# A change to a kernel

A Trainium2 kernel in raw Bass for eight cores. Each change is traced through the code before it is run; then its result is given, and at the end why.

## The inputs

From the reference program:

~~~python
kernel_name = 'mk_seq_postln_d1_jaxref_2048_55da3d'
~~~

The reference program's inputs, by name, type and shape, before any split over the cores:

~~~text
L0_attn_hidden_states: float32 [2, 8192, 2048]
L0_attn_wq_a: float32 [1536, 2048]
L0_attn_q_norm_w: float32 [1536]
L0_attn_wq_b: float32 [3072, 1536]
L0_attn_wkv_a: float32 [576, 2048]
L0_attn_kv_norm_w: float32 [512]
L0_attn_wkv_b: float32 [4096, 512]
L0_attn_wo: float32 [2048, 2048]
L0_ffn_w_gate: int8 [2048, 8192]
L0_ffn_w_up: int8 [2048, 8192]
L0_ffn_w_down: int8 [8192, 2048]
L0_ffn_s_gate: float32 [8192]
L0_ffn_s_up: float32 [8192]
L0_ffn_s_down: float32 [2048]
~~~

## The kernel

This version passes the check below. Parts that the changes do not touch are left out, as marked.

~~~python
import contextlib
import numpy as np
import ml_dtypes
import concourse.bass as bass
import concourse.mybir as mybir
from concourse.bass_utils import run_bass_kernel_spmd
F32 = mybir.dt.float32
BF16 = mybir.dt.bfloat16
I8 = mybir.dt.int8
AF = mybir.ActivationFunctionType
ALU = mybir.AluOpType
AX = mybir.AxisListType
P = 128
B = 2
S = 8192
T = 2048
H = 2048
NH = 16
QL = 1536
KVL = 512
DN = 128
DR = 64
DV = 128
DQ = DN + DR
INTER = 8192
SCALE = float(1.0 / np.sqrt(DQ))
RMS_EPS = 1e-6
LN_EPS = 1e-5
B_OFF = 50.0
N_CORES = 8
NKS = S // P
NQT = T // P
class Tensors:
    pass
class Pool:
    def __init__(self, nc):
        self.nc = nc
        self.stack = contextlib.ExitStack()
    def sb(self, name, shape, dtype):
        return self.stack.enter_context(self.nc.sbuf_tensor(name, shape, dtype))
    def ps(self, name, shape, dtype):
        return self.stack.enter_context(self.nc.psum_tensor(name, shape, dtype))
    def free(self):
        self.stack.close()
@contextlib.contextmanager
def fresh_semaphores(nc):
    before = nc.snapshot_sems()
    yield
    nc.clear_and_free_semaphores(nc.allocated_since(before))
    nc.all_engine_barrier()
def turn(n, slots):
    return 16 * (n // slots + 1)
def declare(nc):
    d = Tensors()
    def given(name, shape, dtype):
        return nc.dram_tensor(name, shape, dtype, kind="ExternalInput").ap()
    def spilled(name, shape, dtype):
        return nc.dram_tensor(name, shape, dtype, kind="Internal").ap()
# ... lines 59 to 73 left out
    d.sd = given("sd", [1, H], F32)
    d.cosk = given("cosk", [P, NKS, 32], BF16)
    d.sink = given("sink", [P, NKS, 32], BF16)
    d.cosq = given("cosq", [P, NQT, NH, 32], F32)
    d.sinq = given("sinq", [P, NQT, NH, 32], F32)
    d.ident = given("ident", [P, P], F32)
    d.qfn = spilled("qfn_sp", [NH, P, T], BF16)
    d.qfp = spilled("qfp_sp", [NQT, DR, NH, P], BF16)
    d.ao = spilled("attn_sp", [NH, P, T], BF16)
    d.h1 = spilled("h1_sp", [NQT, P, H], F32)
    d.h1t = spilled("h1t_sp", [NQT, P, H], BF16)
    d.out = nc.dram_tensor("out", [T, H], F32, kind="ExternalOutput").ap()
    return d
def constants(nc, d, keep):
# ... lines 88 to 94 left out
    s_ident = nc.alloc_semaphore("k_ident")
    s_load = nc.alloc_semaphore("k_load")
    def pool(g):
        g.dma_start(k.ident[:], d.ident).then_inc(s_ident, 16)
        g.wait_ge(s_ident, 16)
    def sync(s):
        s.dma_start(k.sg[:], d.sg).then_inc(s_load, 16)
        s.dma_start(k.su[:], d.su).then_inc(s_load, 16)
        s.wait_ge(s_load, 32)
    def dve(v):
        v.memset(k.eps_r[:], RMS_EPS)
        v.memset(k.eps_l[:], LN_EPS)
        v.memset(k.onesr_f[:], 1.0)
# ... lines 108 to 112 left out
def stage_q_lora(nc, d, k, q_lora):
# ... lines 114 to 126 left out
    x_ld = [nc.alloc_semaphore(f"b_x_ld{i}") for i in range(3)]
    w_ld = nc.alloc_semaphore("b_w_ld")
    n_ld = nc.alloc_semaphore("b_n_ld")
    n_mm = nc.alloc_semaphore("b_n_mm")
    n_cp = nc.alloc_semaphore("b_n_cp")
    xtr = nc.alloc_semaphore("b_xtr")
    xcp = nc.alloc_semaphore("b_xcp")
    qlm = nc.alloc_semaphore("b_qlm")
    qcp = nc.alloc_semaphore("b_qcp")
    s_add = nc.alloc_semaphore("b_s_add")
    rstd = nc.alloc_semaphore("b_rstd")
    scl = nc.alloc_semaphore("b_scl")
    qtok = nc.alloc_semaphore("b_qtok")
    qtr = nc.alloc_semaphore("b_qtr")
    qev = nc.alloc_semaphore("b_qev")
    def pool(g):
        g.dma_start(wqa[:], d.wqa.rearrange("a p b -> p a b")).then_inc(w_ld, 16)
        for i in range(NQT):
            if i >= 3:
                g.wait_ge(xtr, i - 2)
            g.dma_start(xw[i % 3][:], d.xo[i * P:(i + 1) * P, :]).then_inc(x_ld[i % 3], 16)
    def sync(s):
        s.dma_start(qnw_row[:], d.qnw).then_inc(n_ld, 16)
    def pe(t):
        def x_transpose(i):
            t.wait_ge(x_ld[i % 3], turn(i, 3))
            if i >= 2:
                t.wait_ge(xcp, i - 1)
            for c in range(16):
                mm = t.transpose(trx_ps[i % 2][:, c * P:(c + 1) * P],
                                 xw[i % 3][:, c * P:(c + 1) * P], k.ident[:])
            mm.then_inc(xtr, 1)
        def q_transpose(i):
            t.wait_ge(qtok, i + 1)
            if i >= 1:
                t.wait_ge(qev, i)
            for j in range(12):
                mm = t.transpose(trb_ps[:, j * P:(j + 1) * P],
                                 qltok[i % 2][:, j * P:(j + 1) * P], k.ident[:])
            mm.then_inc(qtr, 1)
        t.wait_ge(n_ld, 16)
        for seg in range(3):
            if seg >= 1:
                t.wait_ge(n_cp, seg)
            t.matmul(ql_ps[0][:], k.onesr_f[:], qnw_row[0:1, seg * 512:(seg + 1) * 512],
                     start=True, stop=True).then_inc(n_mm, 1)
        t.wait_ge(w_ld, 16)
        x_transpose(0)
# ... lines 175 to 193 left out
    def act(sc):
        for i in range(NQT):
            for seg in range(3):
                n = 3 * i + seg
                sc.wait_ge(qlm, n + 1)
                if i >= 2 and seg == 0:
                    sc.wait_ge(qtok, i - 1)
                if i >= 1 and seg == 0:
                    sc.wait_ge(scl, i)
                sc.copy(qltmp[i % 2][:, seg * 512:(seg + 1) * 512], ql_ps[n % 2][:])
                if n >= 1:
                    sc.wait_ge(qcp, n)
                sc.activation(sqj[:], ql_ps[n % 2][:], AF.Square,
                              accum_out=stat[:, seg:seg + 1]).then_inc(qcp, 1)
            sc.wait_ge(qcp, 3 * i + 3)
            sc.activation(stat[:, 3:4], stat[:, 0:1], AF.Identity,
                          bias=stat[:, 1:2]).then_inc(s_add, 1)
            sc.wait_ge(s_add, 3 * i + 1)
            sc.activation(stat[:, 4:5], stat[:, 3:4], AF.Identity,
                          bias=stat[:, 2:3]).then_inc(s_add, 1)
            sc.wait_ge(s_add, 3 * i + 2)
            sc.activation(stat[:, 5:6], stat[:, 4:5], AF.Ln,
                          bias=k.eps_r[:, 0:1], scale=1.0 / QL).then_inc(s_add, 1)
            sc.wait_ge(s_add, 3 * i + 3)
            sc.activation(stat[:, 6:7], stat[:, 5:6], AF.Exp, scale=-0.5).then_inc(rstd, 1)
    def dve(v):
        def x_copy(i):
            v.wait_ge(xtr, i + 1)
            if i >= 3:
                v.wait_ge(qlm, 3 * (i - 2))
            v.tensor_copy(xT[i % 3][:],
                          trx_ps[i % 2].ap().rearrange("p (c f) -> p c f", c=16)).then_inc(xcp, 1)
        def q_copy(i):
            v.wait_ge(qtr, i + 1)
            v.tensor_copy(q_lora[:, :, i * P:(i + 1) * P],
                          trb_ps.ap().rearrange("p (j f) -> p j f", j=12)).then_inc(qev, 1)
# ... lines 230 to 257 left out
def stage_q_heads(nc, d, k, q_lora):
# ... lines 259 to 265 left out
    sinq = [m.sb(f"sinq{i}", [P, NH, 32], F32) for i in range(2)]
    rope = [m.sb(f"p_rope{i}", [P, NH, 32], F32) for i in range(4)]
    qn_ps = [m.ps(f"qn_ps{i}", [P, 512], F32) for i in range(2)]
    qp_ps = [m.ps(f"qp_ps{i}", [P, NH * DR], F32) for i in range(2)]
    trp_ps = m.ps("trp_ps", [DR, NH * P], BF16)
    wp_ld = nc.alloc_semaphore("p_wp_ld")
    wn_ld = [nc.alloc_semaphore(f"p_wn_ld{i}") for i in range(2)]
    tab_ld = [nc.alloc_semaphore(f"p_tab_ld{i}") for i in range(2)]
    qn_st = [nc.alloc_semaphore(f"p_qn_st{i}") for i in range(2)]
    qp_st = [nc.alloc_semaphore(f"p_qp_st{i}") for i in range(2)]
    qnm = nc.alloc_semaphore("p_qnm")
    qne = nc.alloc_semaphore("p_qne")
    qpm = nc.alloc_semaphore("p_qpm")
    r_a = nc.alloc_semaphore("p_r_a")
    r_b = nc.alloc_semaphore("p_r_b")
    r_c = nc.alloc_semaphore("p_r_c")
    ptr = nc.alloc_semaphore("p_ptr")
    pev = nc.alloc_semaphore("p_pev")
    def pool(g):
        g.dma_start(wqbp[:], d.wqbp).then_inc(wp_ld, 16)
        for h in range(NH):
            if h >= 2:
                g.wait_ge(qnm, 4 * (h - 1))
            g.dma_start(wqbn[h % 2][:], d.wqbn[h]).then_inc(wn_ld[h % 2], 16)
    def sync(s):
        for h in range(NH):
            s.wait_ge(qne, 4 * (h + 1))
            s.dma_start(d.qfn[h], qfnb[h % 2][:]).then_inc(qn_st[h % 2], 16)
        s.dma_start(cosq[0][:], d.cosq[:, 0, :, :]).then_inc(tab_ld[0], 16)
        s.dma_start(sinq[0][:], d.sinq[:, 0, :, :]).then_inc(tab_ld[0], 16)
        for i in range(NQT):
# ... lines 297 to 302 left out
            s.wait_ge(pev, i + 1)
            s.dma_start(d.qfp[i], qfpst[i % 2].ap().rearrange(
                "p (nh f) -> p nh f", nh=NH)).then_inc(qp_st[i % 2], 16)
        for b in range(2):
# ... lines 307 to 338 left out
    def act(sc):
        for h in range(NH):
            if h >= 2:
                sc.wait_ge(qn_st[h % 2], turn(h - 2, 2))
            for w in range(4):
                n = 4 * h + w
                sc.wait_ge(qnm, n + 1)
                sc.copy(qfnb[h % 2][:, w * 512:(w + 1) * 512], qn_ps[n % 2][:]).then_inc(qne, 1)
    def dve(v):
        for i in range(NQT):
# ... lines 349 to 356 left out
            cos, sin = cosq[i % 2][:], sinq[i % 2][:]
            v.tensor_tensor(rope[0][:], pe_in[:, :, 0, :], cos, ALU.mult)
            v.tensor_tensor(rope[1][:], pe_in[:, :, 1, :], sin, ALU.mult).then_inc(r_a, 1)
            v.tensor_tensor(rope[2][:], pe_in[:, :, 0, :], sin, ALU.mult)
            v.tensor_tensor(rope[3][:], pe_in[:, :, 1, :], cos, ALU.mult).then_inc(r_b, 1)
            v.wait_ge(r_a, i + 1)
            v.tensor_sub(q_out[:, :, 0, :], rope[0][:], rope[1][:])
            v.wait_ge(r_b, i + 1)
            v.tensor_add(q_out[:, :, 1, :], rope[2][:], rope[3][:]).then_inc(r_c, 1)
            v.wait_ge(ptr, i + 1)
            if i >= 2:
# ... lines 368 to 376 left out
def stage_kv(nc, d, k, kv_c, k_pe):
# ... lines 378 to 380 left out
    wkva = m.sb("wkva_sb", [P, 16, 576], BF16)
    cosk = m.sb("cosk_sb", [P, NKS, 32], BF16)
    sink = m.sb("sink_sb", [P, NKS, 32], BF16)
    xw = [m.sb(f"xw{i}", [P, H], BF16) for i in range(3)]
    xT = [m.sb(f"xT{i}", [P, 16, P], BF16) for i in range(3)]
    kvtok = [m.sb(f"kvtok{i}", [P, KVL], BF16) for i in range(2)]
    kpet = [m.sb(f"kpet{i}", [P, DR], BF16) for i in range(2)]
    tmpf = m.sb("tmpf", [P, KVL], F32)
    rope = [m.sb(f"rope{i}", [P, 32], F32) for i in range(4)]
    stat = m.sb("stat", [P, 4], F32)
    sqj = m.sb("sqj", [P, 512], BF16)
    kv_ps = [m.ps(f"kv_ps{i}", [P, 576], F32) for i in range(2)]
    tr_ps = [m.ps(f"tr_ps{i}", [P, 2048], BF16) for i in range(2)]
    x_ld = [nc.alloc_semaphore(f"a_x_ld{i}") for i in range(3)]
    w_ld = nc.alloc_semaphore("a_w_ld")
    n_ld = nc.alloc_semaphore("a_n_ld")
    n_mm = nc.alloc_semaphore("a_n_mm")
    n_cp = nc.alloc_semaphore("a_n_cp")
    xtr = nc.alloc_semaphore("a_xtr")
    xcp = nc.alloc_semaphore("a_xcp")
    ttr = nc.alloc_semaphore("a_ttr")
    tcp = nc.alloc_semaphore("a_tcp")
    kvm = nc.alloc_semaphore("a_kvm")
    sqd = nc.alloc_semaphore("a_sqd")
    lnd = nc.alloc_semaphore("a_lnd")
    rstd = nc.alloc_semaphore("a_rstd")
    scl = nc.alloc_semaphore("a_scl")
    r_b = nc.alloc_semaphore("a_r_b")
    tok = nc.alloc_semaphore("a_tok")
    order = [("x", 0), ("x", 1)]
    for i in range(NKS):
        if i + 2 < NKS:
            order.append(("x", i + 2))
        if i >= 1:
            order.append(("t", i - 1))
    order.append(("t", NKS - 1))
    place = {what: n for n, what in enumerate(order)}
    def pool(g):
        g.dma_start(wkva[:], d.wkva.rearrange("a p b -> p a b")).then_inc(w_ld, 16)
        for i in range(NKS):
            if i >= 3:
                g.wait_ge(xtr, i - 2)
            g.dma_start(xw[i % 3][:], d.xf[i * P:(i + 1) * P, :]).then_inc(x_ld[i % 3], 16)
    def sync(s):
        s.dma_start(cosk[:], d.cosk).then_inc(n_ld, 16)
        s.dma_start(sink[:], d.sink).then_inc(n_ld, 16)
        s.dma_start(kvw_row[:], d.kvnw).then_inc(n_ld, 16)
    def pe(t):
        def half_free(n):
            if n >= 2:
                kind, i = order[n - 2]
                t.wait_ge(xcp if kind == "x" else tcp, i + 1)
        def x_transpose(i):
            n = place["x", i]
            t.wait_ge(x_ld[i % 3], turn(i, 3))
            half_free(n)
            for c in range(16):
                mm = t.transpose(tr_ps[n % 2][:, c * P:(c + 1) * P],
                                 xw[i % 3][:, c * P:(c + 1) * P], k.ident[:])
            mm.then_inc(xtr, 1)
        def kv_transpose(i):
            n = place["t", i]
            t.wait_ge(tok, i + 1)
            half_free(n)
            for j in range(4):
                t.transpose(tr_ps[n % 2][:, j * P:(j + 1) * P],
                            kvtok[i % 2][:, j * P:(j + 1) * P], k.ident[:])
            t.transpose(tr_ps[n % 2][0:DR, 4 * P:5 * P], kpet[i % 2][:],
                        k.ident[:]).then_inc(ttr, 1)
        t.wait_ge(n_ld, 48)
        t.matmul(kv_ps[0][:, 0:512], k.onesr_f[:], kvw_row[0:1, :],
                 start=True, stop=True).then_inc(n_mm, 1)
        t.wait_ge(w_ld, 16)
        x_transpose(0)
        x_transpose(1)
        for i in range(NKS):
            if i + 2 < NKS:
                x_transpose(i + 2)
            t.wait_ge(xcp, i + 1)
            if i == 0:
                t.wait_ge(n_cp, 1)
            if i >= 2:
                t.wait_ge(sqd, i - 1)
                t.wait_ge(r_b, i - 1)
            for c in range(16):
                t.matmul(kv_ps[i % 2][:, 0:512], xT[i % 3][:, c, :], wkva[:, c, 0:512],
                         start=(c == 0), stop=(c == 15))
            for c in range(16):
                mm = t.matmul(kv_ps[i % 2][:, 512:576], xT[i % 3][:, c, :],
                              wkva[:, c, 512:576], start=(c == 0), stop=(c == 15))
            mm.then_inc(kvm, 1)
            if i >= 1:
                kv_transpose(i - 1)
        kv_transpose(NKS - 1)
    def act(sc):
        def x_copy(i):
            sc.wait_ge(xtr, i + 1)
            if i >= 3:
                sc.wait_ge(kvm, i - 2)
            sc.copy(xT[i % 3][:], tr_ps[place["x", i] % 2].ap().rearrange(
                "p (c f) -> p c f", c=16)).then_inc(xcp, 1)
        x_copy(0)
        x_copy(1)
        for i in range(NKS):
            if i + 2 < NKS:
                x_copy(i + 2)
            sc.wait_ge(kvm, i + 1)
            if i >= 1:
                sc.wait_ge(scl, i)
            sc.activation(sqj[:], kv_ps[i % 2][:, 0:512], AF.Square,
                          accum_out=stat[:, 0:1]).then_inc(sqd, 1)
            sc.wait_ge(sqd, i + 1)
            sc.activation(stat[:, 1:2], stat[:, 0:1], AF.Ln,
                          bias=k.eps_r[:, 0:1], scale=1.0 / KVL).then_inc(lnd, 1)
            sc.wait_ge(lnd, i + 1)
            sc.activation(stat[:, 2:3], stat[:, 1:2], AF.Exp, scale=-0.5).then_inc(rstd, 1)
    def dve(v):
        def kv_copy(i):
            half = tr_ps[place["t", i] % 2]
            at = i * P
            v.wait_ge(ttr, i + 1)
            v.tensor_copy(kv_c[:, :, at:at + P],
                          half.ap()[:, 0:512].rearrange("p (j f) -> p j f", j=4))
            v.tensor_copy(k_pe[0:DR, at:at + P], half.ap()[0:DR, 4 * P:5 * P])
            v.tensor_copy(k_pe[DR:P, at:at + P], half.ap()[0:DR, 4 * P:5 * P]).then_inc(tcp, 1)
        v.wait_ge(n_mm, 1)
        v.tensor_copy(kvw_bc[:], kv_ps[0][:, 0:512]).then_inc(n_cp, 1)
        for i in range(NKS):
            if i >= 1:
                kv_copy(i - 1)
            v.wait_ge(rstd, i + 1)
            if i == 0:
                v.wait_ge(n_ld, 48)
                v.wait_ge(n_cp, 1)
            if i >= 1:
                v.wait_ge(tok, i)
            if i >= 2:
                v.wait_ge(ttr, i - 1)
            v.tensor_scalar(tmpf[:], kv_ps[i % 2][:, 0:512], stat[:, 2:3], None,
                            ALU.mult).then_inc(scl, 1)
            pe_in = kv_ps[i % 2].ap()[:, 512:576].rearrange("p (d two) -> p two d", two=2)
            k_out = kpet[i % 2].ap().rearrange("p (d two) -> p two d", two=2)
            cos, sin = cosk[:, i, :], sink[:, i, :]
            v.tensor_tensor(rope[0][:], pe_in[:, 0, :], cos, ALU.mult)
            v.tensor_tensor(rope[1][:], pe_in[:, 1, :], sin, ALU.mult)
            v.tensor_tensor(rope[2][:], pe_in[:, 0, :], sin, ALU.mult)
            v.tensor_tensor(rope[3][:], pe_in[:, 1, :], cos, ALU.mult).then_inc(r_b, 1)
            v.wait_ge(scl, i + 1)
            v.tensor_tensor(kvtok[i % 2][:], tmpf[:], kvw_bc[:], ALU.mult)
            v.wait_ge(r_b, i + 1)
            v.tensor_sub(k_out[:, 0, :], rope[0][:], rope[1][:])
            v.tensor_add(k_out[:, 1, :], rope[2][:], rope[3][:]).then_inc(tok, 1)
        kv_copy(NKS - 1)
    pool(nc.gpsimd)
    sync(nc.sync)
    pe(nc.tensor)
    act(nc.scalar)
    dve(nc.vector)
    nc.all_engine_barrier()
    m.free()
BEHIND = {
    2: (("kf", 0), ("kf", 1)),
    6: (("sum", 1),),
    18: (("kf", 2), ("kf", 3)),
    34: (("nk", 0), ("kf", 4), ("kf", 5)),
    50: (("kf", 6), ("kf", 7)),
    66: (("vv", 0), ("vv", 1)),
    70: (("sum", 0),),
    82: (("nk", 1), ("vv", 2), ("vv", 3)),
    98: (("nq", 0), ("vv", 4), ("vv", 5)),
    114: (("row", 0), ("vv", 6), ("vv", 7)),
    122: (("bias", 0),),
}
AHEAD = (
    ("np", 0), ("np", 1), ("kf", 0), ("kf", 1), ("kf", 2), ("kf", 3), ("nk", 0),
    ("kf", 4), ("kf", 5), ("kf", 6), ("kf", 7), ("nk", 1), ("vv", 0), ("vv", 1), ("vv", 2),
    ("vv", 3), ("nq", 0), ("vv", 4), ("vv", 5), ("row", 0), ("vv", 6), ("vv", 7), ("bias", 0),
)
NST = 2 * NKS
RING = 3
def tasks_behind(h, n):
    out = []
    for kind, i in BEHIND.get(n, ()):
        if kind == "sum":
            if i == 0 or h >= 1:
                out.append((kind, h - i, i))
        elif h + 1 < NH:
            out.append((kind, h + 1, i))
    return out
def ring_turns():
    uses = [(kind, 0, i) for kind, i in AHEAD]
    for h in range(NH):
        for n in range(NST):
            uses.append(("s", h, n))
            uses += tasks_behind(h, n)
    uses.append(("sum", NH - 1, 1))
    return {use: r for r, use in enumerate(uses)}
def stage_attention(nc, d, k, kv_c, k_pe):
    HF = T // 2
    m = Pool(nc)
    kf = [m.sb(f"kf{i}", [P, S], BF16) for i in range(2)]
    vt = [m.sb(f"V{i}", [P, NKS, DV], BF16) for i in range(2)]
    qfn = [m.sb(f"qfn{i}", [P, T], BF16) for i in range(2)]
    qfp = [m.sb(f"qfp{i}", [P, T], BF16) for i in range(2)]
    at = m.sb("at_sb", [P, 6, HF], BF16)
    lac = m.sb("lac_sb", [P, 2 * HF], F32)
    lsum = m.sb("lsum_sb", [P, HF], F32)
    avs = m.sb("avs_sb", [P, HF], F32)
    aob = [m.sb(f"aob{i}", [P, HF], BF16) for i in range(2)]
    wkvb = [m.sb(f"wkvb{i}", [P, 4, 256], BF16) for i in range(2)]
    sq = m.sb("sq_sb", [P, 8 * 512], BF16)
    ident_f = m.sb("c_ident_f", [P, P], F32)
    ones_p = m.sb("c_ones_p", [P, P], F32)
    ones_c = m.sb("c_ones_c", [P, 32], BF16)
    kpm = m.sb("kpm_sb", [P, 4], F32)
    mst = m.sb("mst_sb", [P, 4], F32)
    mx = m.sb("mx_sb", [1, 8], F32)
    bias = m.sb("bias_sb", [P, 2], F32)
    scp = [m.ps(f"scp{i}", [P, HF], F32) for i in range(RING)]
    avp = m.ps("avp", [P, HF], F32)
    c_ld = nc.alloc_semaphore("c_c_ld")
    c_set = nc.alloc_semaphore("c_c_set")
    w_ld = [nc.alloc_semaphore(f"c_w_ld{i}") for i in range(2)]
    q_ld = [nc.alloc_semaphore(f"c_q_ld{i}") for i in range(2)]
    o_st = [nc.alloc_semaphore(f"c_o_st{i}") for i in range(2)]
    full = nc.alloc_semaphore("c_full")
    free = [nc.alloc_semaphore(f"c_free{i}") for i in range(RING)]
    sqd = nc.alloc_semaphore("c_sqd")
    mxd = nc.alloc_semaphore("c_mxd")
    rtd = nc.alloc_semaphore("c_rtd")
    lad = nc.alloc_semaphore("c_lad")
    avm = nc.alloc_semaphore("c_avm")
    aod = nc.alloc_semaphore("c_aod")
    rcd = nc.alloc_semaphore("c_rcd")
    aom = nc.alloc_semaphore("c_aom")
    ring = ring_turns()
    def bank(use):
        return scp[ring[use] % RING]
    def written(use):
        return ring[use] + 1
    def emptied(use):
        return free[ring[use] % RING], ring[use] // RING + 1
    def squared(h, i):
        return 2 + 9 * h + i + 1
    def added(g):
        ps, ks = divmod(g, NKS)
        return 32 * ps + max(ks // 2 - 1, 0) + 1
    def pool(g):
        for h in range(NH):
            if h >= 2:
                g.wait_ge(full, written(("vv", h - 2, 7)))
            g.dma_start(wkvb[h % 2][:], d.wkvb[h]).then_inc(w_ld[h % 2], 16)
    def sync(s):
        def q_load(h):
            b = h % 2
            if h >= 2:
                s.wait_ge(full, written(("s", h - 2, NST - 1)))
            s.dma_start(qfn[b][:], d.qfn[h]).then_inc(q_ld[b], 16)
            s.dma_start(qfp[b].ap()[0:DR].rearrange("p (n f) -> p n f", f=P),
                        d.qfp[:, :, h, :].rearrange("n p f -> p n f")).then_inc(q_ld[b], 16)
            s.dma_start(qfp[b].ap()[DR:P].rearrange("p (n f) -> p n f", f=P),
                        d.qfp[:, :, h, :].rearrange("n p f -> p n f")).then_inc(q_ld[b], 16)
        def o_store(h, qh):
            s.wait_ge(aom, 2 * h + qh + 1)
            s.dma_start(d.ao[h][:, qh * HF:(qh + 1) * HF], aob[qh][:]).then_inc(o_st[qh], 16)
        s.dma_start(ident_f[:], d.ident).then_inc(c_ld, 16)
        q_load(0)
        q_load(1)
        for h in range(NH):
            if h >= 1:
                o_store(h - 1, 1)
            if h >= 1 and h + 1 < NH:
                q_load(h + 1)
            o_store(h, 0)
        o_store(NH - 1, 1)
        for b in range(2):
            s.wait_ge(o_st[b], 16 * NH)
    def pe(t):
        def room(use):
            r = ring[use]
            if r >= RING:
                t.wait_ge(free[r % RING], r // RING)
        def key_part(h, i):
            room(("kf", h, i))
            if i == 0:
                t.wait_ge(w_ld[h % 2], turn(h, 2))
            for half in range(2):
                at0 = i * 1024 + half * 512
                for c in range(4):
                    mm = t.matmul(bank(("kf", h, i))[:, half * 512:(half + 1) * 512],
                                  wkvb[h % 2][:, c, 0:DN], kv_c[:, c, at0:at0 + 512],
                                  start=(c == 0), stop=(c == 3))
            mm.then_inc(full, 1)
        def value_part(h, i):
            room(("vv", h, i))
            for sl in range(8):
                at0 = (i * 8 + sl) * P
                for c in range(4):
                    mm = t.matmul(bank(("vv", h, i))[:, sl * P:(sl + 1) * P],
                                  kv_c[:, c, at0:at0 + P], wkvb[h % 2][:, c, DN:256],
                                  start=(c == 0), stop=(c == 3))
            mm.then_inc(full, 1)
        def norms_rope(i):
            room(("np", 0, i))
            t.wait_ge(c_set, 1)
            t.wait_ge(sqd, i + 1)
            for half in range(2):
                for g in range(4):
                    at0 = (half * 4 + g) * 512
                    mm = t.matmul(bank(("np", 0, i))[32 * g:32 * g + 32, half * 512:(half + 1) * 512],
                                  ones_c[0:DR, :], sq[0:DR, at0:at0 + 512],
                                  start=True, stop=True, tile_position=(0, 32 * g))
            mm.then_inc(full, 1)
        def norms_keys(h, i):
            room(("nk", h, i))
            t.wait_ge(sqd, squared(h, 4 * i + 3))
            for half in range(2):
                for g in range(4):
                    at0 = (half * 4 + g) * 512
                    mm = t.matmul(bank(("nk", h, i))[32 * g:32 * g + 32, half * 512:(half + 1) * 512],
                                  ones_c[:], sq[:, at0:at0 + 512],
                                  start=True, stop=True, tile_position=(0, 32 * g))
            mm.then_inc(full, 1)
        def norms_queries(h):
            room(("nq", h, 0))
            t.wait_ge(sqd, squared(h, 8))
            for g in range(4):
                t.matmul(bank(("nq", h, 0))[32 * g:32 * g + 32, 0:512], ones_c[:],
                         sq[:, g * 512:(g + 1) * 512],
                         start=True, stop=False, tile_position=(0, 32 * g))
            for g in range(4):
                mm = t.matmul(bank(("nq", h, 0))[32 * g:32 * g + 32, 0:512], ones_c[0:DR, :],
                              sq[0:DR, 2048 + g * 512:2048 + (g + 1) * 512],
                              start=False, stop=True, tile_position=(0, 32 * g))
            mm.then_inc(full, 1)
        def norms_row(h):
            room(("row", h, 0))
            t.wait_ge(c_ld, 16)
            t.wait_ge(mxd, 2 * h + 1)
            t.wait_ge(*emptied(("nq", h, 0)))
            t.matmul(bank(("row", h, 0))[0:1, 0:P], mst[:, 3:4], ident_f[:], start=True, stop=True)
            t.matmul(bank(("row", h, 0))[0:1, P:2 * P], mst[:, 2:3], ident_f[:],
                     start=True, stop=True).then_inc(full, 1)
        def bound(h):
            room(("bias", h, 0))
            t.wait_ge(rtd, 2 * h + 2)
            t.matmul(bank(("bias", h, 0))[:, 0:1], k.onesr_f[:], mx[0:1, 4:5],
                     start=True, stop=True).then_inc(full, 1)
        def row_sums(h, qh):
            room(("sum", h, qh))
            t.wait_ge(lad, 32 * (2 * h + qh + 1))
            for o in (0, 512):
                mm = t.matmul(bank(("sum", h, qh))[:, o:o + 512], ones_p[:], lsum[:, o:o + 512],
                              start=True, stop=True)
            mm.then_inc(full, 1)
        def task(kind, h, i):
            if kind == "kf":
                key_part(h, i)
            elif kind == "vv":
                value_part(h, i)
            elif kind == "np":
                norms_rope(i)
            elif kind == "nk":
                norms_keys(h, i)
            elif kind == "nq":
                norms_queries(h)
            elif kind == "row":
                norms_row(h)
            elif kind == "bias":
                bound(h)
            else:
                row_sums(h, i)
        def scores(h, n):
            qh, ks = divmod(n, NKS)
            q0, b, use = qh * HF, h % 2, ("s", h, n)
            for o in (0, 512):
                t.matmul(bank(use)[:, o:o + 512], kf[b][:, ks * P:(ks + 1) * P],
                         qfn[b][:, q0 + o:q0 + o + 512], start=True, stop=False)
            t.matmul(bank(use)[:, 0:512], k_pe[0:DR, ks * P:(ks + 1) * P],
                     qfp[b][0:DR, q0:q0 + 512],
                     start=False, stop=True, tile_position=(0, 0))
            t.matmul(bank(use)[:, 512:1024], k_pe[DR:P, ks * P:(ks + 1) * P],
                     qfp[b][DR:P, q0 + 512:q0 + 1024],
                     start=False, stop=True, tile_position=(DR, 0)).then_inc(full, 1)
        def weighted(g):
            h, ks, ps = g // NST, g % NKS, g // NKS
            t.wait_ge(*emptied(("s", h, g % NST)))
            if ks == 0 and ps >= 1:
                t.wait_ge(aod, ps)
            for o in (0, 512):
                mm = t.matmul(avp[:, o:o + 512], vt[h % 2][:, ks, :], at[:, g % 6, o:o + 512],
                              start=(ks == 0), stop=(ks == NKS - 1))
            if ks == NKS - 1:
                mm.then_inc(avm, 1)
        def step(h, n):
            g = h * NST + n
            room(("s", h, n))
            scores(h, n)
            if g >= 3:
                weighted(g - 3)
        for kind, i in AHEAD:
            task(kind, 0, i)
        for h in range(NH):
            for n in range(NST):
                if n == 0:
                    t.wait_ge(q_ld[h % 2], 48 * (h // 2 + 1))
                    t.wait_ge(*emptied(("vv", h, 7)))
                step(h, n)
                for kind, to, i in tasks_behind(h, n):
                    task(kind, to, i)
        for g in range(NH * NST - 3, NH * NST):
            weighted(g)
        row_sums(NH - 1, 1)
    def act(sc):
        def evict(kind, h, i):
            use = (kind, h, i)
            sc.wait_ge(full, written(use))
            if kind == "kf":
                sc.copy(kf[h % 2][:, i * 1024:(i + 1) * 1024], bank(use)[:]).then_inc(emptied(use)[0], 1)
            else:
                sc.copy(vt[h % 2][:, i * 8:(i + 1) * 8, :], bank(use).ap().rearrange(
                    "p (sl f) -> p sl f", sl=8)).then_inc(emptied(use)[0], 1)
        def root(h):
            sc.wait_ge(mxd, 2 * h + 2)
            sc.activation(mx[:, 3:4], mx[:, 2:3], AF.Ln, scale=1.0404).then_inc(rtd, 1)
            sc.wait_ge(rtd, 2 * h + 1)
            sc.activation(mx[:, 4:5], mx[:, 3:4], AF.Exp, scale=0.5).then_inc(rtd, 1)
        def reciprocal(h, qh):
            use = ("sum", h, qh)
            ps = 2 * h + qh
            sc.wait_ge(full, written(use))
            sc.activation(lsum[:], bank(use)[:], AF.Ln).then_inc(emptied(use)[0], 1)
            sc.wait_ge(*emptied(use))
            sc.activation(lsum[:], lsum[:], AF.Exp, scale=-1.0).then_inc(rcd, 1)
        def step(h, n):
            use, g = ("s", h, n), h * NST + n
            sc.wait_ge(full, written(use))
            if n == 0:
                sc.wait_ge(*emptied(("bias", h, 0)))
            if g >= 6:
                sc.wait_ge(lad, added(g - 6))
            sc.activation(at[:, g % 6, :], bank(use)[:], AF.Exp, bias=bias[:, h % 2:h % 2 + 1],
                          scale=SCALE).then_inc(emptied(use)[0], 1)
        for kind, i in AHEAD:
            if kind in ("kf", "vv"):
                evict(kind, 0, i)
        root(0)
        for h in range(NH):
            for n in range(NST):
                step(h, n)
                for kind, to, i in tasks_behind(h, n):
                    if kind in ("kf", "vv"):
                        evict(kind, to, i)
                    elif kind == "sum":
                        reciprocal(to, i)
                if n == 119 and h + 1 < NH:
                    root(h + 1)
        reciprocal(NH - 1, 1)
    def dve(v):
        def squares_rope(i):
            if i >= 1:
                v.wait_ge(full, written(("np", 0, i - 1)))
            part = k_pe[0:DR, i * 4096:(i + 1) * 4096]
            v.tensor_tensor(sq[0:DR, :], part, part, ALU.mult).then_inc(sqd, 1)
        def squares_keys(h, i):
            v.wait_ge(*emptied(("kf", h, i)))
            if i == 0:
                v.wait_ge(full, written(("nq", h - 1, 0) if h >= 1 else ("np", 0, 1)))
            if i == 4:
                v.wait_ge(full, written(("nk", h, 0)))
            part = kf[h % 2][:, i * 1024:(i + 1) * 1024]
            v.tensor_tensor(sq[:, (i % 4) * 1024:(i % 4 + 1) * 1024], part, part,
                            ALU.mult).then_inc(sqd, 1)
        def squares_queries(h):
            v.wait_ge(full, written(("nk", h, 1)))
            v.wait_ge(q_ld[h % 2], 48 * (h // 2 + 1))
            v.tensor_tensor(sq[:, 0:T], qfn[h % 2][:], qfn[h % 2][:], ALU.mult)
            v.tensor_tensor(sq[0:DR, T:2 * T], qfp[h % 2][0:DR, :], qfp[h % 2][0:DR, :],
                            ALU.mult).then_inc(sqd, 1)
        def most_rope(i):
            use = ("np", 0, i)
            v.wait_ge(full, written(use))
            v.reduce_max(kpm[:, i:i + 1], bank(use)[:], axis=AX.X).then_inc(emptied(use)[0], 1)
        def most_keys(h, i):
            use = ("nk", h, i)
            v.wait_ge(full, written(use))
            v.reduce_max(mst[:, i:i + 1], bank(use)[:], axis=AX.X).then_inc(emptied(use)[0], 1)
            if i == 1:
                v.wait_ge(*emptied(use))
                v.scalar_tensor_tensor(mst[:, 3:4], mst[:, 0:1], mst[:, 1:2], kpm[:, 2:3],
                                       ALU.max, ALU.add).then_inc(mxd, 1)
        def most_queries(h):
            use = ("nq", h, 0)
            v.wait_ge(full, written(use))
            v.reduce_max(mst[:, 2:3], bank(use)[:, 0:512], axis=AX.X).then_inc(emptied(use)[0], 1)
        def most_row(h):
            use = ("row", h, 0)
            v.wait_ge(full, written(use))
            v.reduce_max(mx[:, 0:2], bank(use).ap()[0:1, 0:2 * P].rearrange(
                "p (two f) -> p two f", two=2), axis=AX.X).then_inc(emptied(use)[0], 1)
            v.wait_ge(*emptied(use))
            v.tensor_tensor(mx[:, 2:3], mx[:, 0:1], mx[:, 1:2], ALU.mult).then_inc(mxd, 1)
        def bound(h):
            use = ("bias", h, 0)
            v.wait_ge(full, written(use))
            v.tensor_scalar(bias[:, h % 2:h % 2 + 1], bank(use)[:, 0:1], -SCALE, B_OFF,
                            ALU.mult, ALU.add).then_inc(emptied(use)[0], 1)
        def add_pair(h, n):
            g = h * NST + n
            ps, ks = divmod(g, NKS)
            if ks == 1:
                return
            v.wait_ge(*emptied(("s", h, n)))
            pair = at.ap()[:, (g - 1) % 6:(g - 1) % 6 + 2, :].rearrange("p two f -> p (two f)")
            if ks == 3:
                first = at.ap()[:, (g - 3) % 6:(g - 3) % 6 + 2, :].rearrange("p two f -> p (two f)")
                if ps >= 1:
                    v.wait_ge(lad, 32 * ps)
                v.tensor_tensor(lac[:], first, pair, ALU.add).then_inc(lad, 1)
            else:
                v.wait_ge(lad, added(g) - 1)
                v.tensor_tensor(lac[:], lac[:], pair, ALU.add).then_inc(lad, 1)
        def close_pass(h, qh):
            ps = 2 * h + qh
            v.wait_ge(avm, ps + 1)
            if ps >= 1:
                v.wait_ge(aom, ps)
            v.tensor_copy(avs[:], avp[:]).then_inc(aod, 1)
            v.wait_ge(lad, 32 * ps + 31)
            v.tensor_tensor(lsum[:], lac[:, 0:HF], lac[:, HF:2 * HF], ALU.add).then_inc(lad, 1)
        def out_scale(h, qh):
            ps = 2 * h + qh
            v.wait_ge(rcd, ps + 1)
            v.wait_ge(aod, ps + 1)
            if h >= 1:
                v.wait_ge(o_st[qh], 16 * h)
            v.tensor_tensor(aob[qh][:], avs[:], lsum[:], ALU.mult).then_inc(aom, 1)
        v.memset(ones_p[:], 1.0)
        v.memset(ones_c[:], 1.0).then_inc(c_set, 1)
# ... lines 920 to 922 left out
        most_rope(1)
        v.wait_ge(*emptied(("np", 0, 1)))
        v.tensor_max(kpm[:, 2:3], kpm[:, 0:1], kpm[:, 1:2]).then_inc(c_set, 1)
        v.wait_ge(c_set, 2)
# ... lines 927 to 936 left out
        for h in range(NH):
            for n in range(NST):
                if n % 2:
                    add_pair(h, n)
# ... lines 941 to 944 left out
                if n == 127:
                    close_pass(h, 1)
                if n == 11 and h >= 1:
                    out_scale(h - 1, 1)
                if h + 1 < NH:
# ... lines 950 to 971 left out
def stage_out(nc, d, k):
# ... lines 973 to 983 left out
    ao_ld = [nc.alloc_semaphore(f"d_ao_ld{i}") for i in range(NH)]
    wo_ld = [nc.alloc_semaphore(f"d_wo_ld{i}") for i in range(NH)]
    x_ld = [nc.alloc_semaphore(f"d_x_ld{i}") for i in range(2)]
    h_st = [nc.alloc_semaphore(f"d_h_st{i}") for i in range(2)]
    ht_st = [nc.alloc_semaphore(f"d_ht_st{i}") for i in range(2)]
    wom = nc.alloc_semaphore("d_wom")
    res = nc.alloc_semaphore("d_res")
    ssum = nc.alloc_semaphore("d_ssum")
    ssq = nc.alloc_semaphore("d_ssq")
    mean = nc.alloc_semaphore("d_mean")
    msq = nc.alloc_semaphore("d_msq")
    cen = nc.alloc_semaphore("d_cen")
    lnd = nc.alloc_semaphore("d_lnd")
    rstd = nc.alloc_semaphore("d_rstd")
    h1d = nc.alloc_semaphore("d_h1d")
    cast = nc.alloc_semaphore("d_cast")
    htr = nc.alloc_semaphore("d_htr")
    hev = nc.alloc_semaphore("d_hev")
    def pool(g):
        for hv in range(NH):
            g.dma_start(wot[:, hv, :], d.wot[hv]).then_inc(wo_ld[hv], 16)
    def sync(s):
        def ht_store(i):
            s.wait_ge(hev, i + 1)
            s.dma_start(d.h1t[i], h1tb[i % 2][:]).then_inc(ht_st[i % 2], 16)
        for hv in range(NH):
            s.dma_start(ao[:, hv, :], d.ao[hv]).then_inc(ao_ld[hv], 16)
        s.dma_start(xo[0][:], d.xo[0:P, :]).then_inc(x_ld[0], 16)
        for i in range(NQT):
# ... lines 1013 to 1025 left out
    def pe(t):
        def transpose(i):
            t.wait_ge(cast, i + 1)
            if i >= 1:
                t.wait_ge(hev, i)
            for c in range(16):
                mm = t.transpose(trd_ps[:, c * P:(c + 1) * P],
                                 h1bf[i % 2][:, c * P:(c + 1) * P], k.ident[:])
            mm.then_inc(htr, 1)
        for i in range(NQT):
            for half in range(2):
                if i >= 1:
                    t.wait_ge(res, 2 * i + half - 1)
                for hv in range(NH):
                    if i == 0 and half == 0:
                        t.wait_ge(ao_ld[hv], 16)
                        t.wait_ge(wo_ld[hv], 16)
                    for ow in range(2):
                        o = half * 1024 + ow * 512
                        mm = t.matmul(wo_ps[half][:, ow * 512:(ow + 1) * 512],
                                      ao[:, hv, i * P:(i + 1) * P], wot[:, hv, o:o + 512],
                                      start=(hv == 0), stop=(hv == 15))
                mm.then_inc(wom, 1)
            if i >= 1:
                transpose(i - 1)
        transpose(NQT - 1)
    def act(sc):
        for i in range(NQT):
            b = i % 2
            sc.wait_ge(res, 2 * i + 2)
            if i >= 1:
                sc.wait_ge(msq, 2 * i)
                sc.wait_ge(ssq, i)
            sc.activation(sqj[:], h1b[b][:], AF.Square, accum_out=stat[:, 2:3]).then_inc(ssq, 1)
            sc.wait_ge(msq, 2 * i + 2)
            sc.activation(stat[:, 3:4], stat[:, 6:7], AF.Ln, bias=k.eps_l[:, 0:1],
                          scale=1.0 / H).then_inc(lnd, 1)
            sc.wait_ge(lnd, i + 1)
            if i >= 1:
                sc.wait_ge(h1d, i)
            sc.activation(stat[:, 4:5], stat[:, 3:4], AF.Exp, scale=-0.5).then_inc(rstd, 1)
            sc.wait_ge(h1d, i + 1)
            if i >= 2:
                sc.wait_ge(htr, i - 1)
            sc.copy(h1bf[b][:], h1b[b][:]).then_inc(cast, 1)
    def dve(v):
        def ht_copy(i):
            v.wait_ge(htr, i + 1)
            if i >= 2:
                v.wait_ge(ht_st[i % 2], turn(i - 2, 2))
            v.tensor_copy(h1tb[i % 2][:], trd_ps[:]).then_inc(hev, 1)
        for i in range(NQT):
            b = i % 2
            for half in range(2):
                v.wait_ge(wom, 2 * i + half + 1)
                if half == 0:
                    v.wait_ge(x_ld[b], turn(i, 2))
                    if i >= 2:
                        v.wait_ge(h_st[b], turn(i - 2, 2))
                        v.wait_ge(cast, i - 1)
                part = slice(half * 1024, (half + 1) * 1024)
                v.tensor_add(h1b[b][:, part], wo_ps[half][:], xo[b][:, part]).then_inc(res, 1)
            v.wait_ge(res, 2 * i + 2)
# ... lines 1089 to 1117 left out
def stage_ffn(nc, d, k):
    NTT = T // 512
# ... lines 1120 to 1136 left out
    ht_ld = [nc.alloc_semaphore(f"e_ht_ld{i}") for i in range(2)]
    gu_ld = [nc.alloc_semaphore(f"e_gu_ld{i}") for i in range(2)]
    wd_ld = [nc.alloc_semaphore(f"e_wd_ld{i}") for i in range(5)]
    hr_ld = [nc.alloc_semaphore(f"e_hr_ld{i}") for i in range(2)]
    o_st = [nc.alloc_semaphore(f"e_o_st{i}") for i in range(2)]
    sd_ld = nc.alloc_semaphore("e_sd_ld")
    sd_mm = nc.alloc_semaphore("e_sd_mm")
    sd_cp = nc.alloc_semaphore("e_sd_cp")
    gum = nc.alloc_semaphore("e_gum")
    sld = nc.alloc_semaphore("e_sld")
    fsd = nc.alloc_semaphore("e_fsd")
    dnm = nc.alloc_semaphore("e_dnm")
    scd = nc.alloc_semaphore("e_scd")
    dev = nc.alloc_semaphore("e_dev")
    ssum = nc.alloc_semaphore("e_ssum")
    mean = nc.alloc_semaphore("e_mean")
    cen = nc.alloc_semaphore("e_cen")
    ssq = nc.alloc_semaphore("e_ssq")
    lnd = nc.alloc_semaphore("e_lnd")
    rstd = nc.alloc_semaphore("e_rstd")
    outd = nc.alloc_semaphore("e_outd")
    def pool(g):
        def gu_load(it):
            iw = it % 64
            if it >= 2:
                g.wait_ge(gum, it - 1)
            g.dma_start(gw[it % 2][:], d.wg[iw]).then_inc(gu_ld[it % 2], 16)
            g.dma_start(uw[it % 2][:], d.wu[iw]).then_inc(gu_ld[it % 2], 16)
# ... lines 1165 to 1180 left out
        def ht_load(tt):
            for j in range(4):
                s.dma_start(h1t[tt % 2][:, :, j * P:(j + 1) * P],
                            d.h1t[tt * 4 + j].rearrange("p (c f) -> p c f", c=16)
                            ).then_inc(ht_ld[tt % 2], 16)
        def hr_load(pr):
            for j in range(2):
                s.dma_start(h1r[j][:], d.h1[2 * pr + j]).then_inc(hr_ld[j], 16)
# ... lines 1189 to 1207 left out
    def pe(t):
        t.wait_ge(sd_ld, 16)
        for o in range(4):
            mm = t.matmul(d_ps[o // 2][:, (o % 2) * 512:(o % 2 + 1) * 512], k.onesr_f[:],
                          sd_row[0:1, o * 512:(o + 1) * 512], start=True, stop=True)
        mm.then_inc(sd_mm, 1)
        for tt in range(NTT):
# ... lines 1215 to 1228 left out
            for sw in range(4):
                pp = sw // 2
                n_sw = tt * 4 + sw
                for g2 in range(32):
# ... lines 1233 to 1236 left out
                    if n == 0:
                        t.wait_ge(sd_cp, 1)
                    if g2 == 0 and n_sw >= 1:
                        t.wait_ge(dev, 2 * n_sw)
                    for i2 in range(2):
                        ic = g2 * 2 + i2
                        for j in range(2):
                            tok = slice((pp * 2 + j) * P, (pp * 2 + j + 1) * P)
                            t.matmul(d_ps[j][:, 0:512], fuse[:, ic, tok],
                                     wd[n % 5][:, i2, 0:512], start=(ic == 0), stop=(ic == 63))
# ... lines 1247 to 1250 left out
    def act(sc):
        for tt in range(NTT):
            for iw in range(64):
                it = tt * 64 + iw
                sc.wait_ge(gum, it + 1)
                if it >= 2:
                    sc.wait_ge(fsd, it - 1)
                sc.activation(silu[it % 2][:], g_ps[it % 2][:], AF.Silu,
                              scale=k.sg[:, iw:iw + 1]).then_inc(sld, 1)
            for n in range(tt * 4, tt * 4 + 4):
                sc.wait_ge(cen, n + 1)
                if n >= 1:
                    sc.wait_ge(ssq, n)
                    sc.wait_ge(lnd, n)
                sc.activation(sqj[:], oc[:], AF.Square, accum_out=stat[:, 2:3]).then_inc(ssq, 1)
                sc.wait_ge(ssq, n + 1)
                sc.activation(stat[:, 3:4], stat[:, 2:3], AF.Ln, bias=k.eps_l[:, 0:1],
                              scale=1.0 / H).then_inc(lnd, 1)
                sc.wait_ge(lnd, n + 1)
                if n >= 1:
                    sc.wait_ge(outd, n)
                sc.activation(stat[:, 4:5], stat[:, 3:4], AF.Exp, scale=-0.5).then_inc(rstd, 1)
    def dve(v):
# ... lines 1274 to 1277 left out
        for tt in range(NTT):
            for iw in range(64):
                it = tt * 64 + iw
                v.wait_ge(sld, it + 1)
                if iw == 0 and tt >= 1:
                    v.wait_ge(dnm, 128 * tt)
                v.scalar_tensor_tensor(fuse[:, iw, :], u_ps[it % 2][:], k.su[:, iw:iw + 1],
                                       silu[it % 2][:], ALU.mult, ALU.mult).then_inc(fsd, 1)
            for pp in range(2):
                pr = tt * 2 + pp
                for oh in range(2):
                    part = slice(oh * 1024, (oh + 1) * 1024)
                    for j in range(2):
                        n = pr * 2 + j
# ... lines 1292 to 1330 left out
def build_program():
    nc = bass.Bass("TRN2", target_bir_lowering=False)
    d = declare(nc)
    keep = Pool(nc)
# ... lines 1335 to 1341 left out
    q.free()
    kv = Pool(nc)
    kv_c = kv.sb("kv_c", [P, 4, S], BF16)
    k_pe = kv.sb("k_pe", [P, S], BF16)
    with fresh_semaphores(nc):
        stage_kv(nc, d, k, kv_c, k_pe)
    with fresh_semaphores(nc):
        stage_attention(nc, d, k, kv_c, k_pe)
    kv.free()
    with fresh_semaphores(nc):
        stage_out(nc, d, k)
# ... lines 1353 to 1404 left out
    def tile_tab(a):
        n = a.shape[0] // P
        return np.ascontiguousarray(a.reshape(n, P, 32).transpose(1, 0, 2))
    def tile_tab_rep(a):
        n = a.shape[0] // P
        r = a.reshape(n, P, 32).transpose(1, 0, 2)[:, :, None, :]
        return np.ascontiguousarray(np.broadcast_to(r, (P, n, NH, 32)))
# ... lines 1412 to 1429 left out
def kernel(**inputs):
    in_maps = _host_layouts(inputs)
    nc = build_program()
    res = run_bass_kernel_spmd(nc, in_maps, core_ids=list(range(N_CORES)))
    outs = [r["out"] for r in res.results]
    full = np.stack(outs, 0).reshape(B, S, H)
    return full.astype(np.float32)
~~~

## The check

Each version is built for the chip and then run in the instruction-level simulator with its race detector on. The run must end, and the outputs must be finite and agree with the reference within bounds. A version can fail by a data race, a semaphore race, a deadlock, NaN or inf, wrong values, a read of memory that it has not written, or a refusal by the build. The simulator fills memory that was never written with NaN and refuses most reads of bytes that still belong to an earlier tile.

## Change 1, to the kernel above

~~~diff
--- before.py
+++ after.py
@@ -539,17 +539,17 @@
     nc.all_engine_barrier()
     m.free()
 BEHIND = {
-    2: (("kf", 0), ("kf", 1)),
-    6: (("sum", 1),),
-    18: (("kf", 2), ("kf", 3)),
-    34: (("nk", 0), ("kf", 4), ("kf", 5)),
-    50: (("kf", 6), ("kf", 7)),
-    66: (("vv", 0), ("vv", 1)),
-    70: (("sum", 0),),
-    82: (("nk", 1), ("vv", 2), ("vv", 3)),
-    98: (("nq", 0), ("vv", 4), ("vv", 5)),
-    114: (("row", 0), ("vv", 6), ("vv", 7)),
-    122: (("bias", 0),),
+    1: (("kf", 0), ("kf", 1)),
+    7: (("sum", 1),),
+    17: (("kf", 2), ("kf", 3)),
+    33: (("nk", 0), ("kf", 4), ("kf", 5)),
+    49: (("kf", 6), ("kf", 7)),
+    65: (("vv", 0), ("vv", 1)),
+    71: (("sum", 0),),
+    81: (("nk", 1), ("vv", 2), ("vv", 3)),
+    97: (("nq", 0), ("vv", 4), ("vv", 5)),
+    113: (("row", 0), ("vv", 6), ("vv", 7)),
+    121: (("bias", 0),),
 }
 AHEAD = (
     ("np", 0), ("np", 1), ("kf", 0), ("kf", 1), ("kf", 2), ("kf", 3), ("nk", 0),
@@ -750,12 +750,16 @@
                 bound(h)
             else:
                 row_sums(h, i)
-        def scores(h, n):
+        def nope(h, n):
             qh, ks = divmod(n, NKS)
             q0, b, use = qh * HF, h % 2, ("s", h, n)
+            room(use)
             for o in (0, 512):
                 t.matmul(bank(use)[:, o:o + 512], kf[b][:, ks * P:(ks + 1) * P],
                          qfn[b][:, q0 + o:q0 + o + 512], start=True, stop=False)
+        def rope(h, n):
+            qh, ks = divmod(n, NKS)
+            q0, b, use = qh * HF, h % 2, ("s", h, n)
             t.matmul(bank(use)[:, 0:512], k_pe[0:DR, ks * P:(ks + 1) * P],
                      qfp[b][0:DR, q0:q0 + 512],
                      start=False, stop=True, tile_position=(0, 0))
@@ -772,12 +776,15 @@
                               start=(ks == 0), stop=(ks == NKS - 1))
             if ks == NKS - 1:
                 mm.then_inc(avm, 1)
-        def step(h, n):
+        def two_steps(h, n):
             g = h * NST + n
-            room(("s", h, n))
-            scores(h, n)
-            if g >= 3:
-                weighted(g - 3)
+            nope(h, n)
+            nope(h, n + 1)
+            rope(h, n)
+            rope(h, n + 1)
+            if g >= 2:
+                weighted(g - 2)
+                weighted(g - 1)
         for kind, i in AHEAD:
             task(kind, 0, i)
         for h in range(NH):
@@ -785,10 +792,11 @@
                 if n == 0:
                     t.wait_ge(q_ld[h % 2], 48 * (h // 2 + 1))
                     t.wait_ge(*emptied(("vv", h, 7)))
-                step(h, n)
+                if n % 2 == 0:
+                    two_steps(h, n)
                 for kind, to, i in tasks_behind(h, n):
                     task(kind, to, i)
-        for g in range(NH * NST - 3, NH * NST):
+        for g in range(NH * NST - 2, NH * NST):
             weighted(g)
         row_sums(NH - 1, 1)
     def act(sc):
~~~

### Trace

1. The diff, in order.
 - `BEHIND`: eleven task positions move to odd indices. Two sums go one later (6→7, 70→71) and the rest one earlier. `ring_turns`, `full` and `free` values shift with them.
 - `scores` splits into `nope` (with `room(use)`, kf/qfn, start=True) and `rope` (k_pe/qfp, stop=True, inc `full`). Both write `scp`.
 - `step` becomes `two_steps`: nope n, nope n+1, rope n, rope n+1, weighted(g-2), weighted(g-1).
 - The main loop calls it on even n. Tasks still follow each n.
 - The tail goes from 3 weighted calls to 2.

2. Does the PE order still match `ring_turns`? The ring lists s0, s1, tasks_behind(1), s2, s3 and so on. On PE, n=0 issues s0 and s1, and key 0 has no tasks. At n=1 no scores are issued, then kf0 and kf1 follow. All keys are odd, so no task lies between the two of a pair. `full` rises at rope(n) and then at rope(n+1), so `written(use)` = ring+1 holds. ACT walks the same uses: step 0, step 1, evict kf0, evict kf1.

3. PSUM groups. `scp` is three [128,1024] F32 tensors (two banks each) plus `avp` with two, which makes eight. Two open groups at once: s n in slot r%3 and s n+1 in (r+1)%3. Could one start=True clear the other's bits? The Trainium skill's PSUM page says the clear covers the bank written, on the quadrants written. The banks differ, so the partial sums survive until rope adds to them.

4. Row tiles. rope(n) writes bank a from row 0 and bank a+1 from row 64; rope(n+1) writes b and b+1. The sequence (0,a), (64,a+1), (0,b), (64,b+1) never puts two row tiles on one bank. The following `weighted` writes `avp`. No collision here.

5. Room waits inside a pair. nope(n+1) waits on use r-2, where r is s n. Could emptying that use need rope(n), which is not yet issued? Every such use precedes s n. ACT empties its uses in order, before step n. Middle trip, n=64: nope(64) waits for s61, nope(65) for s62. Both have been filled by earlier ropes.

6. Uses that DVE empties. After 33 the order is s32, s33, nk, kf4, kf5, s34, so nope(34) waits for nk. The DVE dispatch (lines 941 to 971) is partly left out. In the passing code s35 waited for nk, and `add_pair(35)` needs s35, so most_keys must have stood at n≤34 there. Up to n=34 DVE needs only add_pair(33), hence s33, which is issued before nope(34). The same holds at 81→s82, 97→s98 and 113→s114. For bias the order is s121, bias, s122, s123, s124. Formerly s125 waited, so the DVE `bound` stood at n≤124 and needs at most s123. rope(123) comes before nope(124). These waits close.

7. Tasks with inputs from DVE. norms_keys waits for `sqd`, now after s33 instead of s34. DVE had to produce it before add_pair(35), and everything up to n=34 needs s≤33. norms_queries after 97 and norms_row after 113 (`mxd`, emptied nq) follow the same parity argument. `bound` after 121 waits for `rtd` from `root`, which ACT runs after step 119, and s119 has been issued.

8. The sums moved later. row_sums(h-1,1) after s7 waits for `lad` 32*(2h), given by close_pass at DVE n=127. ACT then runs reciprocal after step 7, and `out_scale(h - 1, 1)` at n=11 waits for `rcd`. s10's room waits for the sum, emptied by ACT before step 8. For sum 0 at 71, the ACT step 71 needs `added(65)` = first add of that pass (ks=3, n=67). PE has issued s71 with s70. Where out_scale(h,0) stands is not printed. In the passing code reciprocal followed step 70, whose `added(64)` is also that n=67 add. A place that let step 70 through lets step 71 through too, since 71 asks for nothing more.

9. Does ACT overwrite `at[:, g % 6]` while PE still reads it? ACT waits for `full` of s g and `lad` for DVE. For g even, weighted up to g-3 precedes rope(g); for g odd, up to g-4. weighted(g-6) is therefore earlier on PE. The Trainium skill's tensor-engine page says matmuls start and complete in program order, so the increment on rope(g) covers that read. Numbers: g=6, slot 0: two_steps(4) issued weighted(2), (3) and two_steps(2) issued (0), (1).

10. weighted's own waits. weighted(g-1) waits for `emptied(("s",..., n-1))`, i.e. ACT's exp of n-1. Does that need anything later on PE? ACT step n-1 needs full (already issued) and lad of add g-7, from DVE pairs no later than g-4 or thereabouts. At a pass start g=134 (n=6): added(128) is the add at n=3, which needs s3 only. No cycle.

11. `avp` turnover. weighted(127) runs in two_steps(h+1,0), giving avm. DVE close_pass at n=127 waits for it. Does PE reach it? nope(0) needs s125 emptied, nope(1) needs s126, weighted(127) needs s127 with added(121), which DVE gave before n=127. weighted(128) comes in two_steps(h+1,2) and waits for `aod`; formerly it was in step 3, also after scores 3. For the mid pass weighted(64) sits after s67 in both versions, so the unprinted close_pass(h,0) place has the same slack: it must be at n≤68, and needs s≤67.

12. Buffer reuse by earlier tasks. kf(h+1) goes to kf[(h+1)%2], last read by s(h-1,127); ACT evicts after `full` of kf, issued later on PE. vv(h+1) after 65 overwrites vt last read by weighted(h-1,127), run at two_steps(h,0). The q_ld and vv7 waits at n==0 still precede nope(h,0).

13. Ends. g=0 skips weighted; two_steps(126) of the last head gives 2044 and 2045; the tail gives 2046 and 2047. Every weighted runs once, and the last carries avm. `rope` and `nope` clash with no name used in `pe`. Each `free` count can be reached by one increment only, since room orders a slot's next write after its previous emptying.

14. Weighing: no fault was found. The riskiest new access is the pair of scores opened before either rope, with the room of n+1 awaited while n is unfinished. It closes because `use` r-2 precedes s n and the odd `BEHIND` keys put DVE-emptied uses opposite an even first step. The forecast is a pass, with a small doubt for the unprinted DVE positions.

Verdict before the run: it passes the check (chance of passing: 90 in 100).

### Result

The version passed the check. It also gave the right result on a Trainium2 chip.

## Why change 1 passed

A near version failed with a data race:

~~~text
PsumBankConflict: PSUM bank conflict (core 0): PE WRITE(scp1) and the earlier PE WRITE(scp1) both use PSUM bank 3, partitions 0-31, and nothing orders them: the earlier instruction is PE instruction #6413 and engine PE is only synchronized with PE instructions through #6395. PSUM collision: two Tensor Engine matmuls from different row tiles (stationary operands at SBUF partitions 64 and 0, tiling mode 64x128) write the same PSUM bank quadrant (partitions 0-127 and 0-127) without ordering. The PE array runs different row tiles of one tiling mode concurrently; on trn2 this is NRT error 1004 (PSUM_COLLISION) at 4 or more fp32 columns per matmul and silently wrong sums at 1-2 columns.
[cut]
~~~

From that version to this one (the hunks that bear on the fault; 2 others are left out):

~~~diff
--- before.py
+++ after.py
@@ -751,10 +751,14 @@
             else:
                 row_sums(h, i)
-        def scores(h, n):
+        def nope(h, n):
             qh, ks = divmod(n, NKS)
             q0, b, use = qh * HF, h % 2, ("s", h, n)
+            room(use)
             for o in (0, 512):
                 t.matmul(bank(use)[:, o:o + 512], kf[b][:, ks * P:(ks + 1) * P],
                          qfn[b][:, q0 + o:q0 + o + 512], start=True, stop=False)
+        def rope(h, n):
+            qh, ks = divmod(n, NKS)
+            q0, b, use = qh * HF, h % 2, ("s", h, n)
             t.matmul(bank(use)[:, 0:512], k_pe[0:DR, ks * P:(ks + 1) * P],
                      qfp[b][0:DR, q0:q0 + 512],
@@ -766,50 +770,20 @@
             h, ks, ps = g // NST, g % NKS, g // NKS
             t.wait_ge(*emptied(("s", h, g % NST)))
+            if ks == 0 and ps >= 1:
+                t.wait_ge(aod, ps)
             for o in (0, 512):
                 mm = t.matmul(avp[:, o:o + 512], vt[h % 2][:, ks, :], at[:, g % 6, o:o + 512],
-                              start=False, stop=(ks == NKS - 1))
+                              start=(ks == 0), stop=(ks == NKS - 1))
             if ks == NKS - 1:
                 mm.then_inc(avm, 1)
-        def half_step(h, n):
-            g = h * NST + n - 3
-            qh, ks = divmod(n, NKS)
-            x, y = qh * HF, qh * HF + 512
-            b, use = h % 2, ("s", h, n)
-            key = slice(ks * P, (ks + 1) * P)
-            hv, kv, ps = (g // NST) % 2, g % NKS, g // NKS
-            sx, sy = bank(use)[:, 0:512], bank(use)[:, 512:1024]
-            ax, ay = avp[:, 0:512], avp[:, 512:1024]
-            first, last = kv == 0, kv == NKS - 1
-            t.matmul(sx, kf[b][0:64, key], qfn[b][0:64, x:x + 512],
-                     start=True, stop=False, tile_position=(0, 0))
-            t.matmul(sy, k_pe[64:P, key], qfp[b][64:P, y:y + 512],
-                     start=True, stop=False, tile_position=(64, 0))
-            t.wait_ge(*emptied(("s", g // NST, g % NST)))
-            if first and ps >= 1:
-                t.wait_ge(aod, ps)
-            t.matmul(ax, vt[hv][0:64, kv, :], at[0:64, g % 6, 0:512],
-                     start=first, stop=False, tile_position=(0, 0))
-            t.matmul(ay, vt[hv][64:P, kv, :], at[64:P, g % 6, 512:1024],
-                     start=first, stop=False, tile_position=(64, 0))
-            t.matmul(sy, kf[b][0:64, key], qfn[b][0:64, y:y + 512],
-                     start=False, stop=False, tile_position=(0, 0))
-            t.matmul(sx, kf[b][64:P, key], qfn[b][64:P, x:x + 512],
-                     start=False, stop=False, tile_position=(64, 0))
-            t.matmul(ay, vt[hv][0:64, kv, :], at[0:64, g % 6, 512:1024],
-                     start=False, stop=last, tile_position=(0, 0))
-            mm = t.matmul(ax, vt[hv][64:P, kv, :], at[64:P, g % 6, 0:512],
-                          start=False, stop=last, tile_position=(64, 0))
-            if last:
-                mm.then_inc(avm, 1)
-            t.matmul(sx, k_pe[0:64, key], qfp[b][0:64, x:x + 512],
-                     start=False, stop=True, tile_position=(0, 0))
-            t.matmul(sy, kf[b][64:P, key], qfn[b][64:P, y:y + 512],
-                     start=False, stop=True, tile_position=(64, 0)).then_inc(full, 1)
-        def step(h, n):
-            room(("s", h, n))
-            if h == 0 and n < 3:
-                scores(h, n)
-            else:
-                half_step(h, n)
+        def two_steps(h, n):
+            g = h * NST + n
+            nope(h, n)
+            nope(h, n + 1)
+            rope(h, n)
+            rope(h, n + 1)
+            if g >= 2:
+                weighted(g - 2)
+                weighted(g - 1)
         for kind, i in AHEAD:
             task(kind, 0, i)
~~~

The place where this could most easily break is the accumulation into `scp`, where 64-row rope matmuls from row tiles 0 and 64 run back to back.

`rope` gives each half of `bank(use)` one row tile: `tile_position=(0, 0)` writes columns 0:512, and `tile_position=(DR, 0)` writes 512:1024, which is the other bank. The second use of the pair is another ring slot, so the four consecutive ropes write four distinct banks. The other contributions, in `nope`, use all 128 rows. Each group's two `start=True` matmuls clear only their own banks, so both open sums survive.

The near version breaks that separation. In `half_step`, `sy` receives `k_pe[64:P, key]` at row 64, then `kf[b][0:64, key]` at row 0, then `kf[b][64:P, key]` at row 64. `sx` alternates likewise. With eight banks in order, scp1's bank 3 is its second half, `sy`. The message names row tiles 64 and 0 in mode 64x128; which of the `sy` writes collided is not printed.

The deciding rule is in both the PSUM page and the message: different row tiles of one tiling mode may not write one bank quadrant unordered. The page's in-order completion of matmuls does not exempt row tiles.

The trace in hindsight. Step 4 decided it: its four-write sequence names the very hazard the near version met, and step 3 keeps the open sums apart. One claim is false. Step 10 says the add at n=3 "needs s3 only"; with ps=2 that add also executes `v.wait_ge(lad, 32 * ps)`, lad 64. `close_pass` supplies it after `avm` from weighted(127), issued in two_steps(1,0), so no cycle arises. Steps 6, 7, 8 and 11 rest on DVE positions that stand in left-out lines and that the trace could only infer; the passing run settles that those placements do not deadlock.

To carry over. When matmuls on part of the array's rows are interleaved or regrouped, list the row tile and PSUM bank of each consecutive one, and check that no bank quadrant receives two different row tiles of one tiling mode without an ordering between them.
